# A change to a kernel

A Trainium2 kernel in raw Bass. Each change is traced through the code before it is run; then its result is given, and at the end why.

## The inputs

From the reference program:

~~~python
kernel_name = 'mk_adaln_d1_jaxref_r8_f899e5'
~~~

The reference program's inputs, by name, type and shape:

~~~text
L0_attn_x: float32 [8, 512, 128]
L0_attn_w_qkv: float32 [384, 128]
L0_attn_w_swiglu: float32 [256, 128]
L0_attn_w_out: float32 [128, 128]
L0_ffn_gate_w: float32 [16, 128]
L0_ffn_w1: float32 [16, 128, 512]
L0_ffn_w2: float32 [16, 512, 128]
L0_c: float32 [8, 128]
L0_wmod: float32 [128, 768]
~~~

## The kernel

This version passes the check below. Parts that the changes do not touch are left out, as marked.

~~~python
import concourse.bass as bass
from concourse import mybir
from contextlib import ExitStack
def adaln_attention_moe(
    nc: bass.Bass,
    x_d: bass.AP,
    w_qkv_d: bass.AP,
    w_swiglu_d: bass.AP,
    w_out_d: bass.AP,
    gate_w_d: bass.AP,
    w1_d: bass.AP,
    w2_d: bass.AP,
    c_d: bass.AP,
    wmod_d: bass.AP,
    out_d: bass.AP,
):
    f32 = mybir.dt.float32
    f32r = mybir.dt.float32r
    bf16 = mybir.dt.bfloat16
    i32 = mybir.dt.int32
    ALU = mybir.AluOpType
    ACT = mybir.ActivationFunctionType
    X = mybir.AxisListType.X
    P = 128
    NB, T, D = x_d.shape
    NJ = T // P
    NTOK = NB * T
    NE, _, FF = w1_d.shape
    NF = FF // P
    CAP = int(1.25 * NTOK / NE)
    CAP += CAP % 2
    NSLOT = NE * CAP
    NPAIR = NE // 2
    PS = 2 * CAP
    NS = PS // P
    EPS_RMS = 1.1920929e-07
    EPS_LN = 1e-05
    NOWHERE = 1 << 20
    C_X1, C_GB, C_TOK, C_PROB, ROW = D, 2 * D, 3 * D, 3 * D + 1, 3 * D + 2
    SA, CA, GA, SB, CB, GB = range(6)
    disp_d = nc.dram_tensor("dispatched_rows", [NSLOT, ROW], f32, kind="Internal").ap()
    ctx = ExitStack()
    with ctx:
        def sb(name, shape, dt=f32):
            return ctx.enter_context(nc.sbuf_tensor(name, shape, dt))
        def sem(name):
            return ctx.enter_context(nc.semaphore(name))
        bank01 = ctx.enter_context(nc.psum_tensor("bank01", [P, 1024], f32))
        bank67 = ctx.enter_context(nc.psum_tensor("bank67", [P, 1024], f32))
        bank2, bank3, bank4, bank5 = [
            ctx.enter_context(nc.psum_tensor(f"bank{n}", [P, 512], f32)) for n in (2, 3, 4, 5)]
        ps_qk = bank01[:, :].rearrange("p (j c) -> p j c", j=NJ)
        ps_t = bank2[:, :]
        ps_rank = bank2[:, 0:NJ * NE]
        ps_v = bank3[:, :].rearrange("p (j c) -> p j c", j=NJ)
        ps_mh = bank3[:, 0:NJ]
        ps_w = bank4[:, :]
        ps_logit = bank4[:, 0:NJ * NE]
        ps_kv = bank5[:, :]
        ps_u = bank67[:, 0:512]
        ps_g = bank67[:, 512:1024]
        ps_xt = bank01[:, 0:PS]
        ps_y = bank67[:, 0:PS]
        ps_h = [bank2, bank3, bank4]
        ps_o = [bank5[:, 0:CAP], bank67[:, PS:PS + CAP]]
        ident = sb("ident", [P, P])
        tri = sb("tri", [P, T])
        ones = sb("ones", [P, T])
        tri_b = sb("tri_b", [P, P], bf16)
        ones_b = sb("ones_b", [P, P], bf16)
        eps = sb("eps", [P, 4])
        rev_i = sb("rev_i", [P, NJ * NE], i32)
        rev = sb("rev", [P, NJ, NE])
        tokid = sb("tokid", [P, NTOK // P], i32)
        blank = sb("blank", [P, ROW])
# ... lines 76 to 100 left out
        NHT = 5
# ... lines 102 to 109 left out
        w1 = [sb(f"w1_{n}", [P, 2, FF]) for n in range(2)]
        w2 = [sb(f"w2_{n}", [P, 2, NF, D]) for n in range(2)]
        w1h, w1l = [[sb(f"{name}{n}", [P, 2, NF, P], f32r) for n in range(2)]
                    for name in ("w1h", "w1l")]
        RING = 4
        hin, rest, HT, xth, xtl = [], [], [], [], []
        with ExitStack() as routed:
            def expert_buffers(buffers, name, shape, n, dt=f32):
                for m in range(len(buffers), n):
                    buffers.append(routed.enter_context(nc.sbuf_tensor(f"{name}{m}", shape, dt)))
            expert_buffers(hin, "hin", [P, NS, D], RING)
            expert_buffers(rest, "rest", [P, NS, ROW - D], RING)
            expert_buffers(HT, "HT", [P, NF, CAP], 2)
            expert_buffers(xth, "xth", [P, PS], 2, f32r)
            expert_buffers(xtl, "xtl", [P, PS], 2, f32r)
            expert_buffers(w1, "w1_", [P, 2, FF], RING)
            expert_buffers(w2, "w2_", [P, 2, NF, D], RING)
            OT = routed.enter_context(nc.sbuf_tensor("OT", [P, PS], f32))
        ewkv = [sb(f"ewkv{n}", [P, NJ, 3, D]) for n in range(2)]
# ... lines 129 to 139 left out
        GT = [sb(f"GT{n}", [P, T]) for n in range(2)]
# ... lines 141 to 159 left out
        slot = sb("slot", [P, NB, NJ], i32)
        yw = junk[:, 0:NS, :]
        x_tiles = x_all[:, :, :, :].rearrange("p b j d -> p (b j) d")
        fin = [x_tiles[:, n * NS:(n + 1) * NS, :] for n in range(RING)]
        rows = sb("rows", [P, NB, NJ, ROW])
        x_in = [sem(f"x_in{n}") for n in range(NB)]
        c_in, wmod_in, w_in, blank_out = [sem(n) for n in ("c_in", "wmod_in", "w_in", "blank_out")]
        mod1_done = sem("mod1_done")
        ones_done = sem("ones_done")
        consts, c_step, mod_ps, mod_step, mod_done = [
            sem(n) for n in ("consts", "c_step", "mod_ps", "mod_step", "mod_done")]
        pool_setup = sem("pool_setup")
        wt_ps, wt_done, diag_done, row_ps, row_done = [
            sem(n) for n in ("wt_ps", "wt_done", "diag_done", "row_ps", "row_done")]
        (ln1_st, ln1_mv, ln1_ln, ln1_rs, xh_done, xhT_ps, hT_done, hsq_done, mh_ps,
         qk_ps, v_ps, ssq_done, nrm_a, nrm_b, nrl_done, nrr_done,
         ew_done, kv_done) = [sem(n) for n in (
             "ln1_st", "ln1_mv", "ln1_ln", "ln1_rs", "xh_done", "xhT_ps", "hT_done", "hsq_done",
             "mh_ps", "qk_ps", "v_ps", "ssq_done", "nrm_a",
             "nrm_b", "nrl_done", "nrr_done", "ew_done", "kv_done")]
        (eqT_ps, ekT_ps, kvT_ps, wsum_done, kvsum_done, den_done, lden_done, rden_done, yT_done, u_ps, g_ps,
         gc_done, eg_done, lg_done, sg_done, gs_done, GT_done) = [sem(n) for n in (
             "eqT_ps", "ekT_ps", "kvT_ps", "wsum_done", "kvsum_done", "den_done", "lden_done", "rden_done",
             "yT_done", "u_ps", "g_ps", "gc_done", "eg_done", "lg_done", "sg_done", "gs_done",
             "GT_done")]
        (x1_ps, x1_done, ln2_st, ln2_mv, ln2_ln, ln2_rs, nm2_done, xh2_done, xh2T_ps, h2T_done, h2_ps,
         h2_done, logit_ps, mx_done, dl_done, pe_done, psm_done, prob_done, cand_done, best_done,
         oh_done, seen_done, rank_ps, rk_done, rank_done, sl_done, slot_done,
         gb_in) = [sem(n) for n in (
             "x1_ps", "x1_done", "ln2_st", "ln2_mv", "ln2_ln", "ln2_rs", "nm2_done", "xh2_done", "xh2T_ps",
             "h2T_done", "h2_ps", "h2_done", "logit_ps", "mx_done", "dl_done", "pe_done",
             "psm_done", "prob_done", "cand_done", "best_done", "oh_done",
             "seen_done", "rank_ps", "rk_done", "rank_done", "sl_done", "slot_done", "gb_in")]
        pool_past = sem("pool_past")
        w1h_done, w1l_done, xth_done = sem("w1h_done"), sem("w1l_done"), sem("xth_done")
        x1_out, scattered = sem("x1_out"), sem("scattered")
        w1_in = [sem(f"w1_in{n}") for n in range(RING)]
        w2_in = [sem(f"w2_in{n}") for n in range(RING)]
        hin_in = [sem(f"hin_in{n}") for n in range(RING)]
        rest_in = [sem(f"rest_in{n}") for n in range(RING)]
        final_out = [sem(f"final_out{n}") for n in range(RING)]
        xt_ps, xt_done, h_ps, h_done, o_ps, o_done, y_ps, yw_done, fin_done = [
            sem(n) for n in ("xt_ps", "xt_done", "h_ps", "h_done", "o_ps", "o_done", "y_ps",
                             "yw_done", "fin_done")]
        def after(eng, s, b, lag=0):
            if isinstance(b, int) and b - lag < 0:
                return
            eng.wait_ge(s, b + 1 - lag)
        def carry_waits(eng, s):
            eng.sem_inc(s, 1)
        freed = {"w": (mod1_done, 1)}
        def claim(pe, bank, reader, b):
            if bank in freed:
                pe.wait_ge(*freed[bank])
            freed[bank] = (reader, b + 1)
        def weigh_sums(eng, b):
            after(eng, rden_done, b)
            after(eng, kvsum_done, b)
            after(eng, g_ps, b, 1)
            after(eng, u_ps, b, 1)
            eng.tensor_tensor(yT[:, :], kvsum[b % 2][:, :], rden[:, :], ALU.mult).then_inc(yT_done, 1)
        def silu(eng, b):
            after(eng, gc_done, b)
            after(eng, sg_done, b)
            after(eng, GT_done, b, 1)
            eng.tensor_tensor(gs[:, :], gc[:, :], sg[:, :], ALU.mult).then_inc(gs_done, 1)
        HEAD = CAP // P
        LAST_PARTS = ((NPAIR - 1, 0, HEAD), (NPAIR, HEAD, NS))
        LAST = NPAIR - 1
        block = ctx.enter_context(nc.Block())
        @block.sync
        def _(sp):
            sp.dma_start(c_sb[:, :], c_d).then_inc(c_in, 16)
            x_v = x_d.rearrange("b (j p) d -> p b j d", p=P)
            sp.dma_start(x_all[:, 0, :, :], x_v[:, 0, :, :]).then_inc(x_in[0], 16)
            sp.dma_start(wmod[:, :, :], wmod_d.rearrange("i (m d) -> i m d", m=6)
                         ).then_inc(wmod_in, 16)
            sp.dma_start(wqkv[:, :, :], w_qkv_d.rearrange("(m e) d -> e m d", m=3)).then_inc(w_in, 16)
            sp.dma_start(wsw[:, :, :], w_swiglu_d.rearrange("(m e) d -> e m d", m=2)).then_inc(w_in, 16)
            sp.dma_start(wout[:, :], w_out_d).then_inc(w_in, 16)
            sp.dma_start(gw[:, :], gate_w_d).then_inc(w_in, 16)
            for b in range(1, NB):
                sp.dma_start(x_all[:, b, :, :], x_v[:, b, :, :]).then_inc(x_in[b], 16)
            sp.wait_ge(pool_setup, 8)
            disp_v = disp_d.rearrange("(n p) c -> p n c", p=P)
            for q in range(NPAIR):
                sp.dma_start(disp_v[:, q * NS:(q + 1) * NS, :],
                             blank[:, :].unsqueeze(1).to_broadcast([P, NS, ROW])).then_inc(blank_out, 16)
            def load_w1(i):
                if i >= RING:
                    sp.wait_ge(w1l_done, i - RING + 1)
                sp.dma_start(w1[i % RING][:, :, :], w1_d[2 * i:2 * i + 2, :, :].rearrange("e d f -> d e f")
                             ).then_inc(w1_in[i % RING], 16)
            def load_w2(i):
                if i >= RING:
                    sp.wait_ge(o_ps, 2 * (i - RING) + 2)
                sp.dma_start(w2[i % RING][:, :, :, :].rearrange("p e f d -> p e (f d)"),
                             w2_d[2 * i:2 * i + 2, :, :].rearrange("e (p f) d -> p e (f d)", f=NF)
                             ).then_inc(w2_in[i % RING], 16)
            for i in range(2):
                load_w1(i)
                load_w2(i)
            sp.wait_ge(row_done, 4)
            for b in range(NB):
                sp.dma_start(rows[:, b, :, C_GB:C_GB + D],
                             gb_row[:, b, :].unsqueeze(1).to_broadcast([P, NJ, D])).then_inc(gb_in, 16)
            for b in range(NB):
                sp.wait_ge(x1_done, b + 1)
                sp.dma_start(out_d[b, :, :].rearrange("(j p) d -> p j d", p=P),
                             rows[:, b, :, C_X1:C_X1 + D]).then_inc(x1_out, 16)
            sp.wait_ge(scattered, 16 * NB * NJ)
            def slots_of(i):
                return disp_d[i * PS:(i + 1) * PS, :].rearrange("(n p) c -> p n c", p=P)
            def load_h2(i):
                if i >= RING:
                    sp.wait_ge(xt_ps, i - RING + 1)
                sp.dma_start(hin[i % RING][:, :, :], slots_of(i)[:, :, 0:D]).then_inc(hin_in[i % RING], 16)
            def load_rest(i):
                if i >= RING:
                    sp.wait_ge(final_out[i % RING], 16 * NS)
                sp.dma_start(rest[i % RING][:, :, :], slots_of(i)[:, :, D:ROW]).then_inc(rest_in[i % RING], 16)
            load_h2(0)
            load_h2(1)
            sp.wait_ge(x1_out, 16 * NB)
            for i in range(NPAIR):
                if i + 2 < NPAIR:
                    load_w1(i + 2)
                    load_w2(i + 2)
                load_rest(i)
                if i + 2 < NPAIR:
                    load_h2(i + 2)
            for n in range(RING):
                sp.wait_ge(final_out[n], 16 * NS * NPAIR // RING)
        @block.gpsimd
        def _(pool):
            pool.memset(ident[:, :], 0.0).then_inc(pool_setup, 1)
            pool.memset(tri[:, :], 1.0).then_inc(pool_setup, 1)
            pool.memset(blank[:, :], 0.0).then_inc(pool_setup, 1)
            pool.memset(ones_b[:, :], 1.0).then_inc(pool_setup, 1)
# ... lines 299 to 304 left out
            pool.memset(blank[:, C_TOK:C_TOK + 1].bitcast(i32), NOWHERE).then_inc(pool_setup, 1)
            pool.affine_select(out=ident[:, :], in_=ident[:, :], compare_op=ALU.not_equal, fill=1.0,
                               base=0, pattern=[[-1, P]], channel_multiplier=1).then_inc(consts, 1)
            pool.affine_select(out=tri[:, 0:P], in_=tri[:, 0:P], compare_op=ALU.is_ge, fill=0.0,
                               base=0, pattern=[[1, P]], channel_multiplier=-1).then_inc(consts, 1)
            pool.wait_ge(consts, 2)
            pool.tensor_copy(tri_b[:, :], tri[:, 0:P]).then_inc(consts, 1)
            rows_t = rows[:, :, :, :].rearrange("p b j c -> p (b j) c")
            pool.tensor_copy(rows_t[:, :, C_TOK].bitcast(i32), tokid[:, :])
            pool.tensor_copy(rev[:, :, :].rearrange("p j e -> p (j e)"), rev_i[:, :]).then_inc(consts, 1)
            pool.memset(ones[:, :], 1.0).then_inc(ones_done, 1)
            def squares(b):
                after(pool, hT_done, b)
                after(pool, mh_ps, b, 1)
                pool.tensor_tensor(hsq[:, :], hT[b % NHT][:, :], hT[b % NHT][:, :], ALU.mult
                                   ).then_inc(hsq_done, 1)
            def count_seen(b):
                after(pool, oh_done, b)
                after(pool, rank_ps, b)
                pool.tensor_tensor(seen[:, :, :], seen[:, :, :], oh[b % 2][:, :, :], ALU.add
                                   ).then_inc(seen_done, 1)
            def scatter(b):
                if b == 0:
                    pool.wait_ge(blank_out, 16 * NPAIR)
                    pool.wait_ge(gb_in, 16 * NB)
                after(pool, prob_done, b)
                after(pool, h2_done, b)
                after(pool, slot_done, b)
                for j in range(NJ):
                    pool.indirect_dma_start(
                        out=disp_d, out_offset=bass.IndirectOffsetOnAxis(ap=slot[:, b, j:j + 1], axis=0),
                        in_=rows[:, b, j, :], in_offset=None, bounds_check=NSLOT - 1,
                        oob_is_err=False).then_inc(scattered, 16)
            squares(0); squares(1); squares(2); silu(pool, 0); squares(3); weigh_sums(pool, 1)
            squares(4); weigh_sums(pool, 2); silu(pool, 1); squares(5); weigh_sums(pool, 3)
            count_seen(0); silu(pool, 3); weigh_sums(pool, 4); scatter(0); squares(6)
            weigh_sums(pool, 5); count_seen(1); squares(7); scatter(1); count_seen(2); scatter(2)
            weigh_sums(pool, 6); count_seen(3); weigh_sums(pool, 7); scatter(3); count_seen(4)
            scatter(4); count_seen(5); scatter(5); count_seen(6); scatter(6); scatter(7)
            pool.wait_ge(x1_out, 16 * NB)
            last_token = pool.to_reg(NTOK - 1)
            def send_tiles(part, i, n0, n1):
                after(pool, fin_done, part)
                carry_waits(pool, pool_past)
                for n in range(n0, n1):
                    pool.indirect_dma_start(
                        out=out_d.rearrange("b t d -> (b t) d"),
                        out_offset=bass.IndirectOffsetOnAxis(
                            ap=rest[i % RING][:, n, C_TOK - D:C_TOK - D + 1].bitcast(i32), axis=0),
                        in_=fin[i % RING][:, n, :], in_offset=None, bounds_check=last_token,
                        oob_is_err=False).then_inc(final_out[i % RING], 16)
            for i in range(LAST):
                send_tiles(i, i, 0, NS)
            for part, n0, n1 in LAST_PARTS:
                send_tiles(part, LAST, n0, n1)
        @block.scalar
        def _(act):
            act.preload_act_table_set("natural_log_exp_and_others")
            def ln1_scale(b):
                after(act, ln1_mv, b)
                act.activation(ln1[:, :], mv1[:, :, 1], ACT.Ln, bias=eps[:, 0:1]).then_inc(ln1_ln, 1)
                act.wait_ge(ln1_ln, b + 1)
                after(act, xh_done, b, 1)
                act.activation(rs1[:, :], ln1[:, :], ACT.Exp, scale=-0.5).then_inc(ln1_rs, 1)
            def modulate1(b):
                after(act, xhT_ps, b)
                after(act, x1_ps, b, NHT)
                if b == 0:
                    act.wait_ge(mod1_done, 1)
                act.activation(hT[b % NHT][:, :], ps_t, ACT.Identity, bias=mod[:, SA, b:b + 1],
                               scale=mod[:, CA, b:b + 1]).then_inc(hT_done, 1)
            def square_sums(b):
                after(act, qk_ps, b)
                after(act, nrm_b, b, 1)
                for j in range(NJ):
                    for m in range(2):
                        last = act.activation(junk[:, 2 * j + m, :], ps_qk[:, j, m * D:(m + 1) * D],
                                              ACT.Square, accum_out=ssq[:, j, m:m + 1])
                last.then_inc(ssq_done, 1)
            def rms_scales(b):
                after(act, nrm_b, b)
                act.activation(nrl[:, :], nrm[:, :], ACT.Ln).then_inc(nrl_done, 1)
                act.wait_ge(nrl_done, b + 1)
                after(act, kv_done, b, 1)
                act.activation(nrr[:, :], nrl[:, :], ACT.Exp, scale=-0.5).then_inc(nrr_done, 1)
# ... lines 390 to 400 left out
            def log_denominator(b):
                after(act, den_done, b)
                after(act, rden_done, b, 1)
                act.activation(lden[:, :], den[:, :], ACT.Ln).then_inc(lden_done, 1)
            def reciprocal(b):
                act.wait_ge(lden_done, b + 1)
                after(act, yT_done, b, 1)
                act.activation(rden[:, :], lden[:, :], ACT.Exp, scale=-1.0).then_inc(rden_done, 1)
            def exp_g(b):
                after(act, gc_done, b)
                after(act, lg_done, b, 1)
                act.activation(eg[:, :], gc[:, :], ACT.Exp, scale=-1.0).then_inc(eg_done, 1)
            def log_g(b):
                act.wait_ge(eg_done, b + 1)
                after(act, sg_done, b, 1)
                act.activation(lg[:, :], eg[:, :], ACT.Ln, bias=eps[:, 2:3]).then_inc(lg_done, 1)
            def sigmoid_g(b):
                act.wait_ge(lg_done, b + 1)
                after(act, gs_done, b, 1)
                act.activation(sg[:, :], lg[:, :], ACT.Exp, scale=-1.0).then_inc(sg_done, 1)
            def ln2_scale(b):
                after(act, ln2_mv, b)
                act.activation(ln2[:, :], mv2[:, :, 1], ACT.Ln, bias=eps[:, 0:1]).then_inc(ln2_ln, 1)
                act.wait_ge(ln2_ln, b + 1)
                after(act, nm2_done, b, 1)
                after(act, xh2_done, b, 1)
                act.activation(rs2[:, :], ln2[:, :], ACT.Exp, scale=-0.5).then_inc(ln2_rs, 1)
            def normalize2(b):
                after(act, nm2_done, b)
                after(act, xh2T_ps, b, 1)
                for j in range(NJ):
                    last = act.activation(xh2[:, j, :], rows[:, b, j, C_X1:C_X1 + D], ACT.Identity,
                                          bias=nm2[:, j:j + 1], scale=rs2[:, j:j + 1])
                last.then_inc(xh2_done, 1)
            def modulate2(b):
                if b == 0:
                    act.wait_ge(mod_done, 1)
                after(act, xh2T_ps, b)
                after(act, logit_ps, b, 1)
                after(act, h2_ps, b, 1)
                act.activation(h2T[:, :], ps_t, ACT.Identity, bias=mod[:, SB, b:b + 1],
                               scale=mod[:, CB, b:b + 1]).then_inc(h2T_done, 1)
            def h2_rows(b):
                after(act, h2_ps, b)
                act.copy(rows[:, b, :, 0:D], ps_g.rearrange("p (j d) -> p j d", d=D)).then_inc(h2_done, 1)
            def exp_logits(b):
                after(act, dl_done, b)
                after(act, psm_done, b, 1)
                act.activation(pe_[:, :, :], dl[:, :, :], ACT.Exp).then_inc(pe_done, 1)
            act.wait_ge(c_in, 16)
            act.activation(c_e[:, :], c_sb[:, :], ACT.Exp, scale=-1.0).then_inc(c_step, 1)
            def keep_weights():
                act.wait_ge(wt_ps, 1)
                act.mul(wqkvT[:, 0:D], bank01[:, 0:D], -1.0)
                act.copy(wqkvT[:, D:3 * D], bank01[:, D:3 * D])
                act.copy(wswT[:, :], bank01[:, 512:512 + 2 * D])
                act.copy(gwT[:, :], bank01[:, 512 + 2 * D:512 + 2 * D + NE]).then_inc(wt_done, 1)
            def keep_row(n):
                dst, src = ((woga, ps_w), (woga, ps_kv), (gb_row, ps_u), (gb_row, ps_t))[n]
                act.wait_ge(row_ps, n + 1)
                half = n % 2
                act.copy(dst[:, 4 * half:4 * half + 4, :], src.rearrange("p (b d) -> p b d", d=D)
                         ).then_inc(row_done, 1)
            ln1_scale(0); keep_weights(); modulate1(0); ln1_scale(1); square_sums(0); modulate1(1)
# ... lines 465 to 479 left out
            log_denominator(7); h2_rows(3); modulate2(4); exp_logits(3); reciprocal(7); normalize2(5)
            exp_g(6); log_g(6); h2_rows(4); exp_logits(4); sigmoid_g(6); modulate2(5); exp_g(7)
            log_g(7); sigmoid_g(7); exp_logits(5); h2_rows(5); ln2_scale(6); normalize2(6)
            modulate2(6); ln2_scale(7); h2_rows(6); exp_logits(6); normalize2(7); modulate2(7)
            h2_rows(7); exp_logits(7)
            HB = 3
            def w1_high(i):
                act.wait_ge(w1_in[i % RING], 16 * (i // RING + 1))
                if i >= 2:
                    act.wait_ge(h_ps, 2 * NF * (i - 1))
                act.copy(w1h[i % 2][:, :, :, :], w1[i % RING][:, :, :].rearrange("p e (m f) -> p e f m", f=NF)
                         ).then_inc(w1h_done, 1)
            def xt_high(i):
                after(act, xt_ps, i)
                if i >= 2:
                    act.wait_ge(h_ps, 2 * NF * (i - 1))
                act.copy(xth[i % 2][:, :], ps_xt).then_inc(xth_done, 1)
            act.preload_act_table_set("gelu_apprx_tanh_and_others")
            w1_high(0)
            w1_high(1)
            xt_high(0)
            def experts(i):
                for c in range(2 * NF):
                    e, f = c // NF, c % NF
                    if c == 2 * NF - 1 and i < LAST:
                        xt_high(i + 1)
                    act.wait_ge(h_ps, 2 * NF * i + c + 1)
                    if f == 0 and i >= 1:
                        act.wait_ge(o_ps, 2 * i - 1 + e)
                    act.activation(HT[e][:, f, :], ps_h[c % HB][:, 0:CAP], ACT.Gelu_apprx_tanh
                                   ).then_inc(h_done, 1)
                if i + 2 < NPAIR:
                    w1_high(i + 2)
# ... lines 513 to 515 left out
        def _(dve):
            def stats1(b):
                dve.wait_ge(x_in[b], 16)
                after(dve, ln1_mv, b, 1)
                for j in range(NJ):
                    last = dve.bn_stats(st1[:, j, :], x_all[:, b, j, :])
                last.then_inc(ln1_st, 1)
            def aggregate1(b):
                dve.wait_ge(ln1_st, b + 1)
                after(dve, ln1_ln, b, 1)
                after(dve, xh_done, b, 1)
                for j in range(NJ):
                    last = dve.bn_aggr(mv1[:, j, :], st1[:, j, :])
                last.then_inc(ln1_mv, 1)
            def normalize1(b):
                after(dve, ln1_rs, b)
                after(dve, xhT_ps, b, 1)
                for j in range(NJ):
                    last = dve.tensor_scalar(xh[:, j, :], x_all[:, b, j, :], mv1[:, j, 0:1],
                                             rs1[:, j:j + 1], ALU.subtract, ALU.mult)
                last.then_inc(xh_done, 1)
            def h_means(b):
                after(dve, mh_ps, b)
                after(dve, nrl_done, b, 1)
                after(dve, nrm_b, b, 1)
                dve.tensor_scalar(nrm[:, 2 * NJ:3 * NJ], ps_mh, 1.0 / D, EPS_RMS, ALU.mult, ALU.add)
                dve.tensor_scalar(mh[:, :], ps_mh, EPS_RMS / D, EPS_RMS * EPS_RMS, ALU.mult, ALU.add
                                  ).then_inc(nrm_a, 1)
            def qk_means(b):
                after(dve, ssq_done, b)
                dve.wait_ge(nrm_a, b + 1)
                dve.scalar_tensor_tensor(nrm[:, 0:2 * NJ].rearrange("p (j m) -> p j m", m=2), ssq[:, :, :],
                                         1.0 / D, mh[:, :].unsqueeze(2).to_broadcast([P, NJ, 2]),
                                         ALU.mult, ALU.add).then_inc(nrm_b, 1)
            def weigh_v(b):
                after(dve, v_ps, b)
                after(dve, ew_done, b)
                t = ewkv[b % 2]
                for j in range(NJ):
                    last = dve.scalar_tensor_tensor(t[:, j, 2, :], ps_v[:, j, :],
                                                    nrr[:, 2 * NJ + j:2 * NJ + j + 1],
                                                    t[:, j, 1, :], ALU.mult, ALU.mult)
                last.then_inc(kv_done, 1)
            def scan_w(b):
                if b == 0:
                    dve.wait_ge(ones_done, 1)
                after(dve, ekT_ps, b)
                after(dve, den_done, b, 1)
                dve.tensor_tensor_scan(wsum[:, :], ones[:, :], ps_w, 1e-06, ALU.mult, ALU.add
                                       ).then_inc(wsum_done, 1)
            def scan_kv(b):
                after(dve, kvT_ps, b)
                after(dve, yT_done, b, 2)
                dve.tensor_tensor_scan(kvsum[b % 2][:, :], ones[:, :], ps_kv, 0.0, ALU.mult, ALU.add
                                       ).then_inc(kvsum_done, 1)
            def denominator(b):
                after(dve, eqT_ps, b)
                dve.wait_ge(wsum_done, b + 1)
                after(dve, lden_done, b, 1)
                dve.scalar_tensor_tensor(den[:, :], ps_g, 1.0, wsum[:, :], ALU.add, ALU.mult
                                         ).then_inc(den_done, 1)
            def clamp_g(b):
                after(dve, g_ps, b)
                after(dve, gs_done, b, 1)
                dve.tensor_scalar(gc[:, :], ps_g, -43.0, None, ALU.max).then_inc(gc_done, 1)
            def gate_u(b):
                after(dve, gs_done, b)
                after(dve, u_ps, b)
                after(dve, x1_ps, b, 2)
                dve.tensor_tensor(GT[b % 2][:, :], gs[:, :], ps_u, ALU.mult).then_inc(GT_done, 1)
            def residual(b):
                after(dve, x1_ps, b)
                dve.tensor_tensor(rows[:, b, :, C_X1:C_X1 + D], x_all[:, b, :, :],
                                  ps_u.rearrange("p (j d) -> p j d", d=D), ALU.add).then_inc(x1_done, 1)
            def stats2(b):
                dve.wait_ge(x1_done, b + 1)
                after(dve, ln2_mv, b, 1)
                for j in range(NJ):
                    last = dve.bn_stats(st2[:, j, :], rows[:, b, j, C_X1:C_X1 + D])
                last.then_inc(ln2_st, 1)
            def aggregate2(b):
                dve.wait_ge(ln2_st, b + 1)
                after(dve, ln2_ln, b, 1)
                after(dve, nm2_done, b, 1)
                for j in range(NJ):
                    last = dve.bn_aggr(mv2[:, j, :], st2[:, j, :])
                last.then_inc(ln2_mv, 1)
            def shift2(b):
                after(dve, ln2_rs, b)
                after(dve, xh2_done, b, 1)
                dve.scalar_tensor_tensor(nm2[:, :], mv2[:, :, 0], -1.0, rs2[:, :], ALU.mult, ALU.mult
                                         ).then_inc(nm2_done, 1)
            def top_value(b):
                after(dve, logit_ps, b)
                lg_v = ps_logit.rearrange("p (j e) -> p j e", e=NE)
                dve.tensor_reduce(mx[:, :], lg_v, X, ALU.max).then_inc(mx_done, 1)
                dve.wait_ge(mx_done, b + 1)
                after(dve, pe_done, b, 1)
                after(dve, cand_done, b, 1)
                dve.tensor_tensor(dl[:, :, :], lg_v, mx[:, :].unsqueeze(2).to_broadcast([P, NJ, NE]),
                                  ALU.subtract).then_inc(dl_done, 1)
            def top_expert(b):
                dve.wait_ge(dl_done, b + 1)
# ... lines 619 to 628 left out
            def top_prob(b):
                after(dve, pe_done, b)
                dve.tensor_reduce(psm[:, :], pe_[:, :, :], X, ALU.add).then_inc(psm_done, 1)
                dve.wait_ge(psm_done, b + 1)
                dve.reciprocal(rows[:, b, :, C_PROB], psm[:, :]).then_inc(prob_done, 1)
            def slots(b):
# ... lines 635 to 645 left out
                dve.scalar_tensor_tensor(slot[:, b, :], sl_a[:, :], float(NE * CAP - 1), sl_o[:, :],
                                         ALU.add, ALU.add).then_inc(slot_done, 1)
            dve.memset(eps[:, 0:1], EPS_LN)
            dve.memset(eps[:, 1:2], 1e-06)
# ... lines 650 to 688 left out
            def diagonal(n):
                dst, m = ((diag_ga, GA), (diag_gb, GB))[n]
                dve.wait_ge(mod_done, 1)
                if n == 0:
                    dve.wait_ge(consts, 4)
                dve.tensor_tensor(dst[:, :, :], ident[:, :].unsqueeze(1).to_broadcast([P, NB, D]),
                                  mod[:, m, :].unsqueeze(2).to_broadcast([P, NB, D]), ALU.mult
                                  ).then_inc(diag_done, 1)
# ... lines 697 to 714 left out
            shift2(4); residual(5); scan_kv(6); stats2(5); aggregate2(5); scan_w(7); denominator(7)
            weigh_v(7); top_value(3); shift2(5); top_expert(3); scan_kv(7); top_prob(3); clamp_g(6)
            slots(3); top_value(4); top_expert(4); top_prob(4); silu(dve, 6); gate_u(6); clamp_g(7)
            slots(4); top_value(5); top_expert(5); residual(6); stats2(6); top_prob(5); aggregate2(6)
            silu(dve, 7); gate_u(7); shift2(6); slots(5); residual(7); stats2(7); aggregate2(7)
            top_value(6); shift2(7); top_expert(6); top_prob(6); slots(6); top_value(7); top_expert(7)
            top_prob(7); slots(7)
            def w1_low(i):
                after(dve, w1h_done, i)
                dve.tensor_tensor(w1l[i % 2][:, :, :, :],
                                  w1[i % RING][:, :, :].rearrange("p e (m f) -> p e f m", f=NF),
                                  w1h[i % 2][:, :, :, :].bitcast(f32), ALU.subtract).then_inc(w1l_done, 1)
            def xt_low(i):
                after(dve, xth_done, i)
                dve.tensor_tensor(xtl[i % 2][:, :], ps_xt, xth[i % 2][:, :].bitcast(f32), ALU.subtract
                                  ).then_inc(xt_done, 1)
            def combine(part, i, n0=0, n1=NS):
                after(dve, y_ps, part)
                dve.wait_ge(rest_in[i % RING], 16 * (i // RING + 1))
                after(dve, fin_done, part, 1)
                for n in range(n0, n1):
                    last = dve.scalar_tensor_tensor(
                        yw[:, n, :], ps_y[:, n * D:(n + 1) * D],
                        rest[i % RING][:, n, C_PROB - D:C_PROB - D + 1],
                        rest[i % RING][:, n, C_GB - D:C_GB], ALU.mult, ALU.mult)
                last.then_inc(yw_done, 1)
                dve.wait_ge(yw_done, part + 1)
                if i >= RING:
                    dve.wait_ge(final_out[i % RING], 16 * NS)
                dve.tensor_tensor(fin[i % RING][:, n0:n1, :], yw[:, n0:n1, :],
                                  rest[i % RING][:, n0:n1, C_X1 - D:C_X1], ALU.add).then_inc(fin_done, 1)
            def experts(i):
                if 1 <= i < LAST:
                    w1_low(i + 1)
                if i >= 1:
                    combine(i - 1, i - 1)
                for e in range(2):
                    dve.wait_ge(o_ps, 2 * i + e + 1)
                    if e == 0:
                        after(dve, y_ps, i, 1)
                    dve.tensor_copy(OT[:, e * CAP:(e + 1) * CAP], ps_o[e]).then_inc(o_done, 1)
                    if e == 0 and i < LAST:
                        xt_low(i + 1)
                    if i == LAST:
                        part, n0, n1 = LAST_PARTS[e]
                        combine(part, i, n0, n1)
            w1_low(0)
            w1_low(1)
            xt_low(0)
            for i in range(NPAIR):
                experts(i)
        @block.tensor
        def _(pe):
            def transpose1(b):
                after(pe, xh_done, b)
                claim(pe, "t", hT_done, b)
                for j in range(NJ):
                    last = pe.transpose(ps_t[:, j * P:(j + 1) * P], xh[:, j, :], ident[:, :])
                last.then_inc(xhT_ps, 1)
            def h_square_sums(b):
                after(pe, hsq_done, b)
                claim(pe, "v", nrm_a, b)
                for j in range(NJ):
                    last = pe.matmul(ps_mh[:, j:j + 1], hsq[:, j * P:(j + 1) * P], tri[:, P:P + 1],
                                     start=True, stop=True)
                last.then_inc(mh_ps, 1)
            def project_qk(b):
                after(pe, hT_done, b)
                if b == 0:
                    pe.wait_ge(wt_done, 1)
                claim(pe, "qk", ew_done, b)
                for j in range(NJ):
                    last = pe.matmul(ps_qk[:, j, :], hT[b % NHT][:, j * P:(j + 1) * P], wqkvT[:, 0:2 * D],
                                     start=True, stop=True)
                last.then_inc(qk_ps, 1)
            def project_v(b):
                after(pe, hT_done, b)
                if b == 0:
                    pe.wait_ge(wt_done, 1)
                claim(pe, "v", kv_done, b)
                for j in range(NJ):
                    last = pe.matmul(ps_v[:, j, :], hT[b % NHT][:, j * P:(j + 1) * P],
                                     wqkvT[:, 2 * D:3 * D], start=True, stop=True)
                last.then_inc(v_ps, 1)
            def to_channels(ps, t, m):
                for j in range(NJ):
                    last = pe.transpose(ps[:, j * P:(j + 1) * P], t[:, j, m, :], ident[:, :])
                return last
            def transpose_q(b):
                after(pe, ew_done, b)
                claim(pe, "g", den_done, b)
                to_channels(ps_g, ewkv[b % 2], 0).then_inc(eqT_ps, 1)
            def transpose_k(b):
                after(pe, ew_done, b)
                claim(pe, "w", wsum_done, b)
                to_channels(ps_w, ewkv[b % 2], 1).then_inc(ekT_ps, 1)
            def transpose_kv(b):
                after(pe, kv_done, b)
                claim(pe, "kv", kvsum_done, b)
                to_channels(ps_kv, ewkv[b % 2], 2).then_inc(kvT_ps, 1)
            def project_g(b):
                after(pe, yT_done, b)
                claim(pe, "g", gc_done, b)
                pe.matmul(ps_g, wswT[:, D:2 * D], yT[:, :], start=True, stop=True).then_inc(g_ps, 1)
            def project_u(b):
                after(pe, yT_done, b)
                claim(pe, "u", GT_done, b)
                pe.matmul(ps_u, wswT[:, 0:D], yT[:, :], start=True, stop=True).then_inc(u_ps, 1)
            def project_out(b):
                after(pe, GT_done, b)
                if b % 4 == 0:
                    pe.wait_ge(row_done, 1 + b // 4)
                claim(pe, "u", x1_done, b)
                for j in range(NJ):
                    pe.matmul(ps_u[:, j * P:(j + 1) * P], hT[b % NHT][:, j * P:(j + 1) * P],
                              diag_ga[:, b, :], start=True, stop=False)
                    last = pe.matmul(ps_u[:, j * P:(j + 1) * P], GT[b % 2][:, j * P:(j + 1) * P],
                                     woga[:, b, :], start=False, stop=True)
                last.then_inc(x1_ps, 1)
            def transpose2(b):
                after(pe, xh2_done, b)
                claim(pe, "t", h2T_done, b)
                for j in range(NJ):
                    last = pe.transpose(ps_t[:, j * P:(j + 1) * P], xh2[:, j, :], ident[:, :])
                last.then_inc(xh2T_ps, 1)
            def logits(b):
                after(pe, h2T_done, b)
                claim(pe, "w", dl_done, b)
                for j in range(NJ):
                    last = pe.matmul(ps_logit[:, j * NE:(j + 1) * NE], h2T[:, j * P:(j + 1) * P], gwT[:, :],
                                     start=True, stop=True)
                last.then_inc(logit_ps, 1)
            def h2_back(b):
                after(pe, h2T_done, b)
                claim(pe, "g", h2_done, b)
                for j in range(NJ):
                    last = pe.transpose(ps_g[:, j * P:(j + 1) * P], h2T[:, j * P:(j + 1) * P], ident[:, :])
                last.then_inc(h2_ps, 1)
            def ranks(b):
                after(pe, oh_done, b)
                after(pe, seen_done, b, 1)
                claim(pe, "t", rk_done, b)
                hot = oh[b % 2]
                pe.matmul(ps_rank, tri_b[:, :], hot[:, :, :].rearrange("p j e -> p (j e)"),
                          start=True, stop=False)
                for j in range(NJ):
                    pe.matmul(ps_rank, ones_b[:, :], seen[:, j, :].unsqueeze(1).to_broadcast([P, NJ, NE]),
                              start=False, stop=False)
                for j in range(NJ - 1):
                    last = pe.matmul(ps_rank[:, (j + 1) * NE:NJ * NE], ones_b[:, :],
                                     hot[:, j, :].unsqueeze(1).to_broadcast([P, NJ - 1 - j, NE]),
                                     start=False, stop=(j == NJ - 2))
                last.then_inc(rank_ps, 1)
            pe.wait_ge(consts, 4)
            pe.wait_ge(c_step, 4)
            pe.transpose(bank3[:, 0:NB], c_s[:, :], ident[0:NB, 0:NB]).then_inc(mod_ps, 1)
            pe.wait_ge(c_step, 5)
            pe.wait_ge(wmod_in, 16)
            for m in (SA, CA):
                last = pe.matmul(bank4[:, m * NB:(m + 1) * NB], wmod[:, m, :], c_T[:, :],
                                 start=True, stop=True)
            last.then_inc(mod_ps, 1)
            def weights_over():
                pe.wait_ge(w_in, 64)
                for m in range(3):
                    pe.transpose(bank01[:, m * D:(m + 1) * D], wqkv[:, m, :], ident[:, :])
                for m in range(2):
                    pe.transpose(bank01[:, 512 + m * D:512 + (m + 1) * D], wsw[:, m, :], ident[:, :])
                pe.transpose(bank01[:, 512 + 2 * D:512 + 2 * D + NE], gw[:, :], ident[0:NE, 0:NE]
                             ).then_inc(wt_ps, 1)
            def modulation_products():
                claim(pe, "v", mod_step, 1)
                for m in (GA, SB, CB, GB):
                    last = pe.matmul(bank3[:, 64 + m * NB:64 + (m + 1) * NB], wmod[:, m, :], c_T[:, :],
                                     start=True, stop=True)
                last.then_inc(mod_ps, 1)
            def row_product(n):
                pe.wait_ge(diag_done, 1 + n // 2)
                bank, dst, lhsT, diag = (
                    ("w", ps_w, wout[:, :], diag_ga), ("kv", ps_kv, wout[:, :], diag_ga),
                    ("u", ps_u, tri[:, P:2 * P], diag_gb), ("t", ps_t, tri[:, P:2 * P], diag_gb))[n]
                claim(pe, bank, row_done, n)
                half = n % 2
                pe.matmul(dst, lhsT, diag[:, 4 * half:4 * half + 4, :].rearrange("p b d -> p (b d)"),
                          start=True, stop=True).then_inc(row_ps, 1)
            weights_over(); transpose1(0); modulation_products(); project_qk(0); h_square_sums(0)
            transpose1(1); project_v(0); row_product(0); row_product(1); project_qk(1); transpose_k(0)
# ... lines 902 to 909 left out
            transpose_q(4); transpose_kv(4); h_square_sums(5); project_u(3); project_v(5)
            project_out(3); transpose2(1); project_g(4); project_u(4); transpose_k(5); transpose1(6)
            transpose_kv(5); transpose_q(5); logits(1); h2_back(1); transpose2(2); project_qk(6)
            transpose1(7); h_square_sums(6); project_out(4); ranks(1); project_g(5); logits(2)
            h_square_sums(7); project_qk(7); h2_back(2); transpose_k(6); ranks(2); project_u(5)
            transpose_q(6); project_v(6); project_out(5); transpose_kv(6); transpose2(3); project_v(7)
            transpose_k(7); transpose_q(7); logits(3); transpose2(4); h2_back(3); transpose_kv(7)
            project_u(6); project_g(6); ranks(3); logits(4); h2_back(4); transpose2(5); project_g(7)
            ranks(4); logits(5); project_out(6); h2_back(5); ranks(5); project_u(7); project_out(7)
            transpose2(6); logits(6); h2_back(6); ranks(6); transpose2(7); logits(7); h2_back(7)
            ranks(7)
            HB = 3
            def xt(i):
                pe.wait_ge(hin_in[i % RING], 16 * (i // RING + 1))
                after(pe, xt_done, i, 1)
                for n in range(NS):
                    last = pe.transpose(ps_xt[:, n * P:(n + 1) * P], hin[i % RING][:, n, :], ident[:, :])
                last.then_inc(xt_ps, 1)
            def rows_back(part, outputs, n0=0, n1=NS):
                pe.wait_ge(o_done, outputs)
                after(pe, yw_done, part, 1)
                for n in range(n0, n1):
                    last = pe.transpose(ps_y[:, n * P:(n + 1) * P], OT[:, n * P:(n + 1) * P], ident[:, :])
                last.then_inc(y_ps, 1)
            def experts(i):
                after(pe, xt_done, i)
                after(pe, w1l_done, i)
                def inner(c):
                    e, f = c // NF, c % NF
                    if c >= HB:
                        pe.wait_ge(h_done, 2 * NF * i + c - HB + 1)
                    elif i >= 1:
                        back = max(q for q in range(2 * NF) if q % HB == c)
                        pe.wait_ge(h_done, 2 * NF * i + (back - 2 * NF + 1))
                    for n, (w, x) in enumerate(((w1h, xth), (w1h, xtl), (w1l, xth))):
                        last = pe.matmul(ps_h[c % HB][:, 0:CAP], w[i % 2][:, e, f, :],
                                         x[i % 2][:, e * CAP:(e + 1) * CAP], start=(n == 0), stop=(n == 2))
                    last.then_inc(h_ps, 1)
                def outer(e):
                    if e == 0:
                        pe.wait_ge(w2_in[i % RING], 16 * (i // RING + 1))
                    if i >= 1:
                        pe.wait_ge(o_done, 2 * i + e - 1)
                    if e == 1:
                        after(pe, yw_done, i, 1)
                    for f in range(NF):
                        pe.wait_ge(h_done, 2 * NF * i + e * NF + f + 1)
                        last = pe.matmul(ps_o[e], w2[i % RING][:, e, f, :], HT[e][:, f, :],
                                         start=(f == 0), stop=(f == NF - 1))
                    last.then_inc(o_ps, 1)
                for c in range(NF):
                    inner(c)
                if i >= 1:
                    rows_back(i - 1, 2 * i)
                for c in range(NF, 2 * NF - 1):
                    inner(c)
                outer(0)
                if i < LAST:
                    xt(i + 1)
                inner(2 * NF - 1)
                if i == LAST:
                    part, n0, n1 = LAST_PARTS[0]
                    rows_back(part, 2 * NPAIR - 1, n0, n1)
                outer(1)
                if i == LAST:
                    part, n0, n1 = LAST_PARTS[1]
                    rows_back(part, 2 * NPAIR, n0, n1)
            xt(0)
            for i in range(NPAIR):
                experts(i)
_INS = ['L0_attn_x', 'L0_attn_w_qkv', 'L0_attn_w_swiglu', 'L0_attn_w_out', 'L0_ffn_gate_w', 'L0_ffn_w1',
        'L0_ffn_w2', 'L0_c', 'L0_wmod']
_OUTS = [((8, 512, 128), 'float32')]
def kernel(**inputs):
    import numpy as _np
    import concourse.bacc as _bacc
    from concourse import mybir as _mybir
    from concourse.bass_utils import run_bass_kernel_spmd as _run
    nc = _bacc.Bacc("TRN2", target_bir_lowering=False, num_devices=1)
    arrays, args = {}, []
    for name in _INS:
        a = _np.ascontiguousarray(inputs[name])
        arrays[f"in_{name}_dram"] = a
        args.append(nc.dram_tensor(f"in_{name}_dram", a.shape, _mybir.dt.from_np(a.dtype), kind="ExternalInput").ap())
    for i, (shape, dtype) in enumerate(_OUTS):
        dt = _mybir.dt.from_np(_np.dtype(dtype))
        args.append(nc.dram_tensor(f"out_{i}_dram", shape, dt, kind="ExternalOutput").ap())
# ... lines 997 to 1001 left out
~~~

## The check

Each version is built for the chip and then run in the instruction-level simulator with its race detector on. The run must end, and the outputs must be finite and agree with the reference within bounds. A version can fail by a data race, a semaphore race, a deadlock, NaN or inf, wrong values, a read of memory that it has not written, or a refusal by the build. The simulator fills memory that was never written with NaN and refuses most reads of bytes that still belong to an earlier tile.

## Change 1, to the kernel above

~~~diff
--- before.py
+++ after.py
@@ -60,6 +60,7 @@
         ps_u = bank67[:, 0:512]
         ps_g = bank67[:, 512:1024]
         ps_xt = bank01[:, 0:PS]
+        ps_x0, ps_x1 = bank01[:, 0:CAP], bank01[:, 512:512 + CAP]
         ps_y = bank67[:, 0:PS]
         ps_h = [bank2, bank3, bank4]
         ps_o = [bank5[:, 0:CAP], bank67[:, PS:PS + CAP]]
@@ -191,6 +192,7 @@
              "psm_done", "prob_done", "cand_done", "best_done", "oh_done",
              "seen_done", "rank_ps", "rk_done", "rank_done", "sl_done", "slot_done", "gb_in")]
         pool_past = sem("pool_past")
+        last_sent = sem("last_sent")
         w1h_done, w1l_done, xth_done = sem("w1h_done"), sem("w1l_done"), sem("xth_done")
         x1_out, scattered = sem("x1_out"), sem("scattered")
         w1_in = [sem(f"w1_in{n}") for n in range(RING)]
@@ -198,6 +200,8 @@
         hin_in = [sem(f"hin_in{n}") for n in range(RING)]
         rest_in = [sem(f"rest_in{n}") for n in range(RING)]
         final_out = [sem(f"final_out{n}") for n in range(RING)]
+        head_in, head_ps, head_high, head_done = [
+            sem(n) for n in ("head_in", "head_ps", "head_high", "head_done")]
         xt_ps, xt_done, h_ps, h_done, o_ps, o_done, y_ps, yw_done, fin_done = [
             sem(n) for n in ("xt_ps", "xt_done", "h_ps", "h_done", "o_ps", "o_done", "y_ps",
                              "yw_done", "fin_done")]
@@ -224,6 +228,7 @@
             after(eng, GT_done, b, 1)
             eng.tensor_tensor(gs[:, :], gc[:, :], sg[:, :], ALU.mult).then_inc(gs_done, 1)
         HEAD = CAP // P
+        CUT = -(-CAP // P)
         LAST_PARTS = ((NPAIR - 1, 0, HEAD), (NPAIR, HEAD, NS))
         LAST = NPAIR - 1
         block = ctx.enter_context(nc.Block())
@@ -273,7 +278,11 @@
             def load_h2(i):
                 if i >= RING:
                     sp.wait_ge(xt_ps, i - RING + 1)
-                sp.dma_start(hin[i % RING][:, :, :], slots_of(i)[:, :, 0:D]).then_inc(hin_in[i % RING], 16)
+                n0 = 0
+                if i == 0:
+                    n0 = CUT
+                    sp.dma_start(hin[0][:, 0:CUT, :], slots_of(0)[:, 0:CUT, 0:D]).then_inc(head_in, 16)
+                sp.dma_start(hin[i % RING][:, n0:, :], slots_of(i)[:, n0:, 0:D]).then_inc(hin_in[i % RING], 16)
             def load_rest(i):
                 if i >= RING:
                     sp.wait_ge(final_out[i % RING], 16 * NS)
@@ -335,6 +344,8 @@
                         out=disp_d, out_offset=bass.IndirectOffsetOnAxis(ap=slot[:, b, j:j + 1], axis=0),
                         in_=rows[:, b, j, :], in_offset=None, bounds_check=NSLOT - 1,
                         oob_is_err=False).then_inc(scattered, 16)
+                    if b == NB - 1:
+                        pool.sem_inc(last_sent, 1)
             squares(0); squares(1); squares(2); silu(pool, 0); squares(3); weigh_sums(pool, 1)
             squares(4); weigh_sums(pool, 2); silu(pool, 1); squares(5); weigh_sums(pool, 3)
             count_seen(0); silu(pool, 3); weigh_sums(pool, 4); scatter(0); squares(6)
@@ -489,6 +500,11 @@
                     act.wait_ge(h_ps, 2 * NF * (i - 1))
                 act.copy(w1h[i % 2][:, :, :, :], w1[i % RING][:, :, :].rearrange("p e (m f) -> p e f m", f=NF)
                          ).then_inc(w1h_done, 1)
+            def xt_high_halves():
+                act.wait_ge(head_ps, 1)
+                act.copy(xth[0][:, 0:CAP], ps_x0).then_inc(head_high, 1)
+                act.wait_ge(xt_ps, 1)
+                act.copy(xth[0][:, CAP:PS], ps_x1).then_inc(xth_done, 1)
             def xt_high(i):
                 after(act, xt_ps, i)
                 if i >= 2:
@@ -497,7 +513,7 @@
             act.preload_act_table_set("gelu_apprx_tanh_and_others")
             w1_high(0)
             w1_high(1)
-            xt_high(0)
+            xt_high_halves()
             def experts(i):
                 for c in range(2 * NF):
                     e, f = c // NF, c % NF
@@ -724,6 +740,13 @@
                 dve.tensor_tensor(w1l[i % 2][:, :, :, :],
                                   w1[i % RING][:, :, :].rearrange("p e (m f) -> p e f m", f=NF),
                                   w1h[i % 2][:, :, :, :].bitcast(f32), ALU.subtract).then_inc(w1l_done, 1)
+            def xt_low_halves():
+                dve.wait_ge(head_high, 1)
+                dve.tensor_tensor(xtl[0][:, 0:CAP], ps_x0, xth[0][:, 0:CAP].bitcast(f32), ALU.subtract
+                                  ).then_inc(head_done, 1)
+                dve.wait_ge(xth_done, 1)
+                dve.tensor_tensor(xtl[0][:, CAP:PS], ps_x1, xth[0][:, CAP:PS].bitcast(f32), ALU.subtract
+                                  ).then_inc(xt_done, 1)
             def xt_low(i):
                 after(dve, xth_done, i)
                 dve.tensor_tensor(xtl[i % 2][:, :], ps_xt, xth[i % 2][:, :].bitcast(f32), ALU.subtract
@@ -758,9 +781,10 @@
                     if i == LAST:
                         part, n0, n1 = LAST_PARTS[e]
                         combine(part, i, n0, n1)
+            dve.wait_ge(scattered, 16 * NB * NJ)
             w1_low(0)
             w1_low(1)
-            xt_low(0)
+            xt_low_halves()
             for i in range(NPAIR):
                 experts(i)
         @block.tensor
@@ -919,6 +943,18 @@
             transpose2(6); logits(6); h2_back(6); ranks(6); transpose2(7); logits(7); h2_back(7)
             ranks(7)
             HB = 3
+            def xt_halves():
+                lo = CAP - HEAD * P
+                pe.wait_ge(head_in, 16)
+                for n in range(HEAD):
+                    pe.transpose(ps_x0[:, n * P:(n + 1) * P], hin[0][:, n, :], ident[:, :])
+                pe.transpose(ps_x0[:, HEAD * P:CAP], hin[0][0:lo, HEAD, :], ident[0:lo, 0:lo]
+                             ).then_inc(head_ps, 1)
+                pe.transpose(ps_x1[:, 0:P - lo], hin[0][lo:P, HEAD, :], ident[lo:P, lo:P])
+                pe.wait_ge(hin_in[0], 16)
+                for n in range(CUT, NS):
+                    last = pe.transpose(ps_x1[:, n * P - CAP:(n + 1) * P - CAP], hin[0][:, n, :], ident[:, :])
+                last.then_inc(xt_ps, 1)
             def xt(i):
                 pe.wait_ge(hin_in[i % RING], 16 * (i // RING + 1))
                 after(pe, xt_done, i, 1)
@@ -932,10 +968,15 @@
                     last = pe.transpose(ps_y[:, n * P:(n + 1) * P], OT[:, n * P:(n + 1) * P], ident[:, :])
                 last.then_inc(y_ps, 1)
             def experts(i):
-                after(pe, xt_done, i)
+                if i == 0:
+                    pe.wait_ge(head_done, 1)
+                else:
+                    after(pe, xt_done, i)
                 after(pe, w1l_done, i)
                 def inner(c):
                     e, f = c // NF, c % NF
+                    if i == 0 and c == NF:
+                        pe.wait_ge(xt_done, 1)
                     if c >= HB:
                         pe.wait_ge(h_done, 2 * NF * i + c - HB + 1)
                     elif i >= 1:
@@ -974,7 +1015,19 @@
                 if i == LAST:
                     part, n0, n1 = LAST_PARTS[1]
                     rows_back(part, 2 * NPAIR, n0, n1)
-            xt(0)
+            def keep_running(cols, n=1):
+                for _ in range(n):
+                    pe.matmul(bank5[:, 0:cols], tri[:, 0:P], tri[:, 0:cols], start=True, stop=True)
+            claim(pe, "kv", o_done, 0)
+            pe.wait_ge(slot_done, NB)
+            keep_running(512)
+            for j in range(NJ):
+                pe.wait_ge(last_sent, j + 1)
+                keep_running(416)
+            pe.wait_ge(scattered, 16 * NB * NJ)
+            keep_running(384, 3)
+            xt_halves()
+            keep_running(256)
             for i in range(NPAIR):
                 experts(i)
 _INS = ['L0_attn_x', 'L0_attn_w_qkv', 'L0_attn_w_swiglu', 'L0_attn_w_out', 'L0_ffn_gate_w', 'L0_ffn_w1',
~~~

### Trace

1. The diff, hunk by hunk.
   - `ps_x0, ps_x1`: views of bank01, columns 0:CAP and 512:512+CAP.
   - New semaphores `last_sent`, `head_in`, `head_ps`, `head_high`, `head_done`.
   - `CUT = ceil(CAP/P)`.
   - `load_h2(0)` becomes two DMAs, on `head_in` and `hin_in[0]`.
   - Pool: `sem_inc(last_sent, 1)` after each scatter of b = NB-1.
   - ACT: `xt_high_halves` replaces `xt_high(0)` (xth[0]).
   - DVE: a wait on `scattered`, and `xt_low_halves` replaces `xt_low(0)` (xtl[0]).
   - PE: `xt_halves` replaces `xt(0)`, `experts(0)` waits on `head_done` and later on `xt_done`, and `keep_running` matmuls go into bank5.

2. Sizes. The output is (8, 512, 128), so NB=8, T=512, D=128, NJ=4, NTOK=4096. PS must fit `ps_xt` beside the 1024 columns of bank01 and be a multiple of 128. NE=16 gives CAP=320, PS=640, NS=5, NPAIR=8. NE=8 gives PS=1280, too wide, and NE=32 gives PS=320, not a multiple of 128. So HEAD=2, CUT=3, lo=320-256=64. `ps_x0` is bank 0, columns 0:320; `ps_x1` is bank 1, tensor columns 512:832. Each lies in one bank.

3. Semaphore count. The printed names add up to 8+4+1+1+5+1+5+18+17+28+1+3+2+20+9 = 123 before and 128 after, against 256 in hardware. SBUF does not grow.

4. The split load. `hin[0][:, 0:3, :]` takes slot rows 0..383 on `head_in`, and `hin[0][:, 3:, :]` takes tiles 3 and 4 on `hin_in[0]`. Does the later reuse of slot 0 still count right? `load_h2(4)` adds 16, giving 32, and `xt(4)` waits `16 * (4 // 4 + 1)` = 32. That load is issued only after `xt_ps >= 1`, the increment on the last transpose of `xt_halves`. The Trainium skill (TensorE page) says matmuls start and complete in program order, so all reads of hin[0] are over and the wait for 16 cannot be met by the later load. For i = 1, n0 is 0 and nothing changes. Both new DMAs stand after SP's wait `scattered, 16 * NB * NJ` = 512.

5. Geometry of `xt_halves`. n=0,1 fill ps_x0 columns 0:256. The third transpose reads `hin[0][0:64, 2, :]` with `ident[0:64, 0:64]`: K=64, M=128, output [128, 64] in columns 256:320, exactly `HEAD*P:CAP`. The fourth reads partitions 64..127 of tile 2 with `ident[64:128, 64:128]`, whose diagonal is ones, into ps_x1 0:64. Then n=3 goes to 384-320=64..192 and n=4 to 192..320. All 320 columns of each half are written. In the old layout column 320 is tile 2, row 64: the same token now at ps_x1 column 0.

6. Is the operand at partition 64 legal? Row tile positions are 0/32/64/96; both operands start at 64, and the output starts at PSUM partition 0 with 128 columns of the array. This closes as legal.

7. Do two row tiles write one bank at once? The PSUM notes in the Trainium skill warn that different row tiles in the same bank × quadrant collide. The (0:64) transpose writes bank 0; the (64:128) one, which could overlap with it, writes bank 1. Neighbours are full 128-row transposes, which use the same rows as either half, so they are not disjoint tiles running side by side. `weights_over` already puts a narrow `gw` transpose behind full ones in a single bank. The chosen column 512 for ps_x1 keeps the only dangerous pair in separate banks.

8. ACT and DVE on bank01. ACT copies ps_x0 after `head_ps >= 1` while PE writes bank 1 only. DVE reads ps_x0 after `head_high >= 1` while ACT may read ps_x1: banks 0 and 1 again. ACT's second copy waits `xt_ps >= 1`, and DVE's second subtraction waits `xth_done >= 1`. The next PE write of bank01 is `xt(1)`, with `after(pe, xt_done, 1, 1)`, i.e. xt_done >= 1, plus PE's own earlier `head_done >= 1`. Every reader is covered, ACT's through DVE's waits.

9. First use of xth[0] and xtl[0]. Their bytes overlay attention buffers. The writes follow `head_ps`, which follows `head_in`, which follows SP's wait for all 32 scatters. Last attention work on ACT, DVE and PE precedes those scatters through `prob_done`, `h2_done` and `slot_done`. The order is as strong as before.

10. PE's expert reads. c < NF takes `x[0][:, 0:320]`, covered by `head_done >= 1` (xtl head; xth head through head_high). At c == NF, `xt_done >= 1` covers columns 320:640, before any e=1 product whatever NF is. ACT's write of xth[0][:, 320:640] and DVE's of the second xtl half are disjoint from the columns PE reads meanwhile. `w1l_done` stays waited. Banks 2 to 4 are free, since `head_done` follows DVE's own wait on all 32 scatters.

11. `keep_running`. The matmul reads `tri[:, 0:P]` and up to `tri[:, 0:512]`; tri has 512 columns, memset in full, then selected on 0:128 before `consts`, and PE waited `consts, 4`. Output is at most 512 fp32 of bank5, one bank. Who still reads bank5? The last claim of "kv" in the printed code is `transpose_kv(7)`, so `claim(pe, "kv", o_done, 0)` emits a wait for `kvsum_done >= 8`, the last scan of ps_kv. The new entry (o_done, 1) is never claimed again, so no wait is stranded on it. `outer(0)` for i=0 later writes bank5 with start=True on the same engine, in order, and DVE reads only after `o_ps >= 1`. Left-over values are overwritten, not added, in columns 0:320.

12. Waits for a deadlock. PE waits slot_done >= 8; DVE's `slots(7)` needs `ranks(7)`, already issued. PE waits last_sent 1..4; Pool makes four increments in `scatter(7)`, one per j, needing nothing later from PE. A single engine increments it, so each value has one source. `last_sent` signals issue only, but no data depends on it. PE and DVE then wait scattered >= 512, the grand total: 8*4*16. SP independently passes the same wait and issues head_in. ACT's `w1_high(0)` and `w1_high(1)` need loads issued long before. DVE's `w1_low` calls need only `w1h_done`. The chain head_in, head_ps, head_high, head_done has no back edge.

13. `exp_qk`, `slots` and `top_expert` are partly left out; the change does not touch them, and the last bank01 read is covered by the scatter chain.

14. Weighing. No fault was found. The riskiest access is the transpose of `hin[0][lo:P, HEAD, :]` in row tile 64, closed by its write to bank 1 and its aligned start partition; next comes bank5, closed by the `kvsum_done >= 8` wait. Remaining doubt lies in the builder's treatment of the partition-64 transpose. The forecast is that the version passes.

Verdict before the run: it passes the check (chance of passing: 88 in 100).

### Result

The version passed the check. It also gave the right result on a Trainium2 chip.

## Why change 1 passed

A near version failed with a data race:

~~~text
PsumBankConflict: PSUM bank conflict (core 0): Activation READ(bank01) and the earlier PE WRITE(bank01) both use PSUM bank 0, partitions 0-31, and nothing orders them: the earlier instruction is PE instruction #493 and engine Activation is only synchronized with PE instructions through #492.
Prior Instruction I-2914 :  PE Matmult wait:S[hin_in0]>=16 out=[dt.float32@bank01_set+384:[[1024, 128], [1, 128]]] in=[dt.float32@ident_set:[[128, 128], [1, 128]], dt.float32@hin0_set+384:[[640, 128], [1, 128]]] start_tensor_calc=True stop_tensor_calc=True is_transpose=True tile_size=(128, 128) tile_position=(0, 0) 
[cut]
~~~

From that version to this one (the hunks that bear on the fault; 2 others are left out):

~~~diff
--- before.py
+++ after.py
@@ -61,4 +61,5 @@
         ps_g = bank67[:, 512:1024]
         ps_xt = bank01[:, 0:PS]
+        ps_x0, ps_x1 = bank01[:, 0:CAP], bank01[:, 512:512 + CAP]
         ps_y = bank67[:, 0:PS]
         ps_h = [bank2, bank3, bank4]
@@ -500,17 +501,18 @@
                 act.copy(w1h[i % 2][:, :, :, :], w1[i % RING][:, :, :].rearrange("p e (m f) -> p e f m", f=NF)
                          ).then_inc(w1h_done, 1)
-            def xt_high(i, c0=0):
+            def xt_high_halves():
+                act.wait_ge(head_ps, 1)
+                act.copy(xth[0][:, 0:CAP], ps_x0).then_inc(head_high, 1)
+                act.wait_ge(xt_ps, 1)
+                act.copy(xth[0][:, CAP:PS], ps_x1).then_inc(xth_done, 1)
+            def xt_high(i):
                 after(act, xt_ps, i)
                 if i >= 2:
                     act.wait_ge(h_ps, 2 * NF * (i - 1))
-                act.copy(xth[i % 2][:, c0:], ps_xt[:, c0:]).then_inc(xth_done, 1)
-            def head_xt_high():
-                act.wait_ge(head_ps, 1)
-                act.copy(xth[0][:, 0:CAP], ps_xt[:, 0:CAP]).then_inc(head_high, 1)
+                act.copy(xth[i % 2][:, :], ps_xt).then_inc(xth_done, 1)
             act.preload_act_table_set("gelu_apprx_tanh_and_others")
             w1_high(0)
             w1_high(1)
-            head_xt_high()
-            xt_high(0, CAP)
+            xt_high_halves()
             def experts(i):
                 for c in range(2 * NF):
@@ -739,12 +741,15 @@
                                   w1[i % RING][:, :, :].rearrange("p e (m f) -> p e f m", f=NF),
                                   w1h[i % 2][:, :, :, :].bitcast(f32), ALU.subtract).then_inc(w1l_done, 1)
-            def xt_low(i, c0=0):
+            def xt_low_halves():
+                dve.wait_ge(head_high, 1)
+                dve.tensor_tensor(xtl[0][:, 0:CAP], ps_x0, xth[0][:, 0:CAP].bitcast(f32), ALU.subtract
+                                  ).then_inc(head_done, 1)
+                dve.wait_ge(xth_done, 1)
+                dve.tensor_tensor(xtl[0][:, CAP:PS], ps_x1, xth[0][:, CAP:PS].bitcast(f32), ALU.subtract
+                                  ).then_inc(xt_done, 1)
+            def xt_low(i):
                 after(dve, xth_done, i)
-                dve.tensor_tensor(xtl[i % 2][:, c0:], ps_xt[:, c0:], xth[i % 2][:, c0:].bitcast(f32),
-                                  ALU.subtract).then_inc(xt_done, 1)
-            def head_xt_low():
-                dve.wait_ge(head_high, 1)
-                dve.tensor_tensor(xtl[0][:, 0:CAP], ps_xt[:, 0:CAP], xth[0][:, 0:CAP].bitcast(f32),
-                                  ALU.subtract).then_inc(head_done, 1)
+                dve.tensor_tensor(xtl[i % 2][:, :], ps_xt, xth[i % 2][:, :].bitcast(f32), ALU.subtract
+                                  ).then_inc(xt_done, 1)
             def combine(part, i, n0=0, n1=NS):
                 after(dve, y_ps, part)
@@ -940,15 +944,22 @@
             ranks(7)
             HB = 3
+            def xt_halves():
+                lo = CAP - HEAD * P
+                pe.wait_ge(head_in, 16)
+                for n in range(HEAD):
+                    pe.transpose(ps_x0[:, n * P:(n + 1) * P], hin[0][:, n, :], ident[:, :])
+                pe.transpose(ps_x0[:, HEAD * P:CAP], hin[0][0:lo, HEAD, :], ident[0:lo, 0:lo]
+                             ).then_inc(head_ps, 1)
+                pe.transpose(ps_x1[:, 0:P - lo], hin[0][lo:P, HEAD, :], ident[lo:P, lo:P])
+                pe.wait_ge(hin_in[0], 16)
+                for n in range(CUT, NS):
+                    last = pe.transpose(ps_x1[:, n * P - CAP:(n + 1) * P - CAP], hin[0][:, n, :], ident[:, :])
+                last.then_inc(xt_ps, 1)
             def xt(i):
                 pe.wait_ge(hin_in[i % RING], 16 * (i // RING + 1))
                 after(pe, xt_done, i, 1)
-                for n in range(CUT if i == 0 else 0, NS):
+                for n in range(NS):
                     last = pe.transpose(ps_xt[:, n * P:(n + 1) * P], hin[i % RING][:, n, :], ident[:, :])
                 last.then_inc(xt_ps, 1)
-            def head_xt():
-                pe.wait_ge(head_in, 16)
-                for n in range(CUT):
-                    last = pe.transpose(ps_xt[:, n * P:(n + 1) * P], hin[0][:, n, :], ident[:, :])
-                last.then_inc(head_ps, 1)
             def rows_back(part, outputs, n0=0, n1=NS):
                 pe.wait_ge(o_done, outputs)
~~~

The weak point is the overlap on bank01: `head_ps` releases ACT while PE is still transposing the rest of pair 0. The deciding rule is that two engines must not use one PSUM bank and quadrant unordered, even at different columns. It comes from the message and the Trainium skill's PSUM page, which agree.

With CAP = 320, PS = 640 and NS = 5, the near version's `head_xt` wrote tiles 0 to 2 into columns 0:384 and raised `head_ps`. `xt(0, ...)` then put tile 3 into columns 384:512, which is still bank 0. ACT's read of `ps_xt[:, 0:CAP]` waited for `head_ps` only. The message shows exactly this: I-2914 writes at `bank01_set+384`, it is PE instruction #493, and Activation is synchronized through #492. The columns are disjoint but the bank is shared.

Here `ps_x0, ps_x1 = bank01[:, 0:CAP], bank01[:, 512:512 + CAP]` puts the halves in separate banks. The transpose carrying `head_ps` is PE's last write to bank 0 until `xt(1)`; tile 2's upper 64 rows and tiles 3 and 4 go to bank 1. ACT reads bank 1 only after `xt_ps`, and DVE follows ACT in each bank through `head_high` and `xth_done`. `xt(1)` waits for `xt_done`, so it cannot re-enter either bank early.

The trace in hindsight. The forecast was right. Step 8 decided it: it pairs ACT's read of `ps_x0` with PE's writes to bank 1, the pair whose near form raced in bank 0. Step 5 supplies the column ranges that this needs. No step that bears on the verdict is false. Step 14 ranks the row-tile transpose as riskiest, while the near run broke on ACT against PE, which step 8 had already closed. The pass and the chip run settle the doubt about the `hin[0][lo:P, HEAD, :]` transpose starting at partition 64: it builds and gives right values. Step 13 is inexact: `slots` and `top_expert` are partly left out, but the name `exp_qk` stands nowhere in the printed code, so what the step says of it cannot be checked here.

To carry over. When a PSUM tile is split so that one engine starts reading the first part while PE still fills the rest, compute the bank of every later PE write up to PE's next wait that covers that engine's read: disjoint columns are not enough, and a tile boundary need not fall on a bank boundary.
